# A change to a kernel

A Trainium2 kernel in raw Bass. Each change is traced through the code before it is run; then its result is given, and at the end why.

## The inputs

From the reference program:

~~~python
kernel_name = 'mk_xattn_seq_d2_seqx_r4_9b0c7c'
~~~

The reference program's inputs, by name, type and shape:

~~~text
x: float32 [16, 256, 256]
ctx_1024: float32 [16, 77, 256]
mask_BxS_ff1: float32 [16, 256]
L0_xattn_sa_wq: float32 [256, 256]
L0_xattn_sa_wk: float32 [256, 256]
L0_xattn_sa_wv: float32 [256, 256]
L0_xattn_sa_wo: float32 [256, 256]
L0_xattn_ca_wq: float32 [256, 256]
L0_xattn_ca_wk: float32 [256, 256]
L0_xattn_ca_wv: float32 [256, 256]
L0_xattn_ca_wo: float32 [256, 256]
L0_xattn_ff_w1: float32 [1024, 256]
L0_xattn_ff_b1: float32 [1024]
L0_xattn_ff_w2: float32 [256, 1024]
L0_xattn_ff_b2: float32 [256]
L0_xattn_ln1_g: float32 [256]
L0_xattn_ln1_b: float32 [256]
L0_xattn_ln2_g: float32 [256]
L0_xattn_ln2_b: float32 [256]
L0_xattn_ln3_g: float32 [256]
L0_xattn_ln3_b: float32 [256]
L1_xattn_Wq: float32 [256, 256]
L1_xattn_bq: float32 [256]
L1_xattn_Wk: float32 [256, 256]
L1_xattn_bk: float32 [256]
L1_xattn_Wv: float32 [256, 256]
L1_xattn_bv: float32 [256]
L1_xattn_Wg: float32 [512, 256]
L1_xattn_bg: float32 [256]
~~~

## The kernel

This version passes the check below. Parts that the changes do not touch are left out, as marked.

~~~python
from contextlib import ExitStack
import concourse.bass as bass
from concourse import mybir
F32 = mybir.dt.float32
F32R = mybir.dt.float32r
BF16 = mybir.dt.bfloat16
I32 = mybir.dt.int32
ACT = mybir.ActivationFunctionType
ALU = mybir.AluOpType
AX = mybir.AxisListType
P = 128
B = 16
S = 256
SC = 77
D = 256
H = 16
DH = D // H
F = 1024
KT = D // P
QT = S // P
NT = B * QT
FT = F // P
CT = B * SC
G = 4
SCALE = 1.0 / 16.0
MASK = -1e10
EPS = 1e-6
TINY = 1e-30
ROOT_BITS, ROOT_SLOPE, ROOT_SHIFT = float(0x5F1FFFF9), -0.703952253, 2.38924456 * 0.703952253
TERMS = [(0, 0), (0, 1), (0, 2), (1, 0), (1, 1), (2, 0)]
NTERM = len(TERMS)
KS = NTERM * DH
CB = 6
CCH = [(c * SC, min(CB, B - c) * SC) for c in range(0, B, CB)]
SCE = SC + 1
def f32(ap):
    return ap.bitcast(F32)
def atleast(eng, s, v):
    if not (isinstance(v, int) and v <= 0):
        eng.wait_ge(s, v)
class Sems:
# ... lines 42 to 49 left out
    def __call__(self, name):
        self.n += 1
        self.held.append(self.nc.alloc_semaphore(f"{name}_{self.n}"))
        return self.held[-1]
def mm3(pe, out, a, b, kts, start=True, stop=True):
    last = None
    seq = [(kt, x, y) for kt in kts for x, y in ((0, 0), (1, 0), (0, 1))]
    for n, (kt, x, y) in enumerate(seq):
        last = pe.matmul(out, a(x, kt), b(y, kt), start=start and n == 0, stop=stop and n == len(seq) - 1)
    return last
# ... lines 60 to 63 left out
        def _(pool):
            nc.gpsimd.memset(t.ident[:], 0.0).then_inc(zeroed, 1)
            nc.gpsimd.memset(t.identb[:], 0.0).then_inc(zeroed, 1)
            nc.gpsimd.memset(t.maskb[:], 0.0).then_inc(zeroed, 1)
            pool.wait_ge(zeroed, 3)
            for m in (t.ident, t.identb):
                nc.gpsimd.affine_select(out=m[:], in_=m[:], compare_op=ALU.not_equal, fill=1.0, base=0,
                                        pattern=[[-1, P]], channel_multiplier=1).then_inc(made, 1)
            nc.gpsimd.affine_select(out=t.maskb[:], in_=t.maskb[:], compare_op=ALU.is_ge, fill=MASK, base=0,
                                    pattern=[[0, G], [-1, P]], channel_multiplier=1).then_inc(made, 1)
def context_products(nc, ctx, sem, t, a, sw, d):
    sb = lambda n, s, ty: ctx.enter_context(nc.sbuf_tensor("x_" + n, s, ty))
    ps = lambda n: ctx.enter_context(nc.psum_tensor("x_" + n, [P, 512], F32))
    A = lambda n: a["L0_xattn_" + n]
    NC = len(CCH)
    NTOK = (CT + P - 1) // P
# ... lines 80 to 90 left out
    wqg = sb("wqg", [P, 2, KT, D], F32R)
    parts = sb("parts", [P, 3, B, KT, SC], BF16)
    rest = [sb(f"rest{i}", [P, 512], F32) for i in range(2)]
    fold = sb("fold", [P, B, 2, KT, SCE], F32R)
    vs = [sb(f"vs{i}", [P, H, 2 * DH], F32) for i in range(2)]
    vv = [sb(f"vv{i}", [P, 2, 2 * D], F32R) for i in range(2)]
    colv = sb("colv", [P, 4], F32)
    bgr, bvr = sb("bgr", [1, D], F32), sb("bvr", [1, D], F32)
    rowf, row = sb("rowf", [1, 2 * D], F32), sb("row", [1, 2, 2 * D], F32R)
    cb0 = sb("cb0", [1, 1], F32)
    cbf, cb = sb("cbf", [1, CT], F32), sb("cb", [1, B, 2, SCE], F32R)
    kps, tps, fps = [ps(f"k{i}") for i in range(2)], [ps(f"t{i}") for i in range(2)], [ps(f"f{i}") for i in range(2)]
    vps, vec = ps("v"), ps("vec")
    w_loaded = {n: sem("xw_" + n) for n in raw}
    small, c_loaded = sem("x_small"), [sem("x_ctx") for _ in range(NC)]
    names = ("pads", "ones", "ch", "cl", "wh", "wl", "k", "kp1", "kr", "kp2", "kp3", "wkq", "wkqh", "wkql", "a", "ah", "al", "w2", "w2h", "w2l", "wqg",
             "wqgh", "wqgl", "vec", "colv", "rowa", "rowb", "rowh", "rowl", "cb", "cbf", "cbh", "cbl", "vv", "vvh", "vvl", "vs", "vsc")
    (s_pads, s_ones, s_ch, s_cl, s_wh, s_wl, s_k, s_kp1, s_kr, s_kp2, s_kp3, s_wkq, s_wkqh, s_wkql, s_a, s_ah, s_al, s_w2, s_w2h, s_w2l, s_wqg,
     s_wqgh, s_wqgl, s_vec, s_colv, s_rowa, s_rowb, s_rowh, s_rowl, s_cb, s_cbf, s_cbh, s_cbl, s_vv, s_vvh, s_vvl, s_vs,
     s_vsc) = (sem("x_" + n) for n in names)
    k_stored, a_stored, g_stored, row_stored, cb_stored = (sem("x_stored_" + n) for n in ("k", "a", "g", "row", "cb"))
    vv_stored, vs_stored = [sem("x_vv_stored") for _ in range(2)], [sem("x_v_stored") for _ in range(2)]
# ... lines 113 to 116 left out
    two = lambda v: v[:].rearrange("p (k s) -> p k s", k=KT)
    byb = lambda v, c0, cn: v[:, c0:c0 + cn].rearrange("p (b s) -> p b s", s=SC)
    with nc.Block() as block:
        @block.sync
        def _(sp):
            src = a["ctxT"].rearrange("(k p) c -> p k c", p=P)
            for i, (c0, cn) in enumerate(CCH):
                sp.dma_start(cf[:, :, c0:c0 + cn], src[:, :, c0:c0 + cn]).then_inc(c_loaded[i], 16)
            for n, w in (("cwv", A("ca_wv")), ("wv", a["L1_xattn_Wv"]), ("wg1", a["L1_xattn_Wg"][0:D, :]), ("swq", A("sa_wq")),
                         ("swk", A("sa_wk")), ("swv", A("sa_wv")), ("swo", A("sa_wo"))):
                sp.dma_start(raw[n], lay(w)).then_inc(w_loaded[n], 16)
            for i in range(2):
                sp.dma_start(t.x[i][:], a["xT"][i].rearrange("(k p) s -> p k s", p=P)).then_inc(t.x_loaded[i], 16)
            for n, v in t.rows.items():
                sp.dma_start(v[:], A(n).partition_broadcast(P)).then_inc(small, 16)
            for n, v in t.cols.items():
                sp.dma_start(v[:], a[n + "_col"]).then_inc(small, 16)
            sp.dma_start(t.mask[:], a["maskT"]).then_inc(small, 16)
            for i in range(NTOK):
                r = rows_of(i)
                sp.wait_ge(s_vvl, i + 1)
                sp.dma_start(d.vv[i * P:i * P + r], f32(vv[i % 2][0:r].rearrange("p x c -> p (x c)"))).then_inc(vv_stored[i % 2], 16)
                sp.wait_ge(s_vsc, i + 1)
                sp.dma_start(d.vc[i * P:i * P + r], vs[i % 2][0:r].rearrange("p h c -> p (h c)")).then_inc(vs_stored[i % 2], 16)
            sp.wait_ge(s_wqgl, 1)
            sp.dma_start(d.wqg, f32(wqg[:].rearrange("p x k c -> p (x k c)"))).then_inc(g_stored, 16)
            sp.wait_ge(s_rowl, 1)
            sp.dma_start(d.row, f32(row[:].rearrange("o x c -> o (x c)"))).then_inc(row_stored, 16)
            sp.wait_ge(s_cbl, NC)
            sp.dma_start(d.cb, f32(cb[:].rearrange("o b x s -> o (b x s)"))).then_inc(cb_stored, 16)
            for v in t.x_loaded:
                sp.wait_ge(v, 16)
            for v in (k_stored, a_stored, g_stored, row_stored, cb_stored):
                sp.wait_ge(v, 16)
            for i in range(2):
                sp.wait_ge(vv_stored[i], 16 * (NTOK // 2))
                sp.wait_ge(vs_stored[i], 16 * (NTOK // 2))
            sp.wait_ge(small, 16 * (len(t.rows) + len(t.cols) + 1 + 2))
# ... lines 155 to 217 left out
        def _(act):
            for n, w in (("wkT", a["WkT"]), ("wqT", a["WqT"]), ("cwk", A("ca_wk")), ("wvT", a["WvT"]), ("wg2", a["L1_xattn_Wg"][D:2 * D, :])):
                act.dma_start(raw[n], lay(w)).then_inc(w_loaded[n], 16)
            act.dma_start(bgr[:], a["L1_xattn_bg"].unsqueeze(0)).then_inc(small, 16)
            act.dma_start(bvr[:], a["L1_xattn_bv"].unsqueeze(0)).then_inc(small, 16)
            def weight_high(i):
                n, hi, lo, s = split[i]
                act.wait_ge(w_loaded[n], 16)
                nc.scalar.activation(hi, raw[n], ACT.Copy, scale=s).then_inc(s_wh, 1)
            weight_high(0)
            for c, (c0, cn) in enumerate(CCH):
                act.wait_ge(c_loaded[c], 16)
                nc.scalar.activation(ch[:, :, c0:c0 + cn], cf[:, :, c0:c0 + cn], ACT.Copy).then_inc(s_ch, 1)
            for n in range(KT * NC):
                ot, c = divmod(n, NC)
                c0, cn = CCH[c]
                act.wait_ge(s_k, n + 1)
                nc.scalar.activation(parts[:, 0, c0 // SC:(c0 + cn) // SC, ot, :], byb(kps[n % 2], 0, cn), ACT.Copy).then_inc(s_kp1, 1)
                act.wait_ge(s_kr, n + 1)
                nc.scalar.activation(parts[:, 1, c0 // SC:(c0 + cn) // SC, ot, :], byb(rest[n % 2], 0, cn), ACT.Copy).then_inc(s_kp2, 1)
            act.wait_ge(s_wkq, 1)
            nc.scalar.activation(wkq[0][:], two(fps[0]), ACT.Copy, scale=SCALE).then_inc(s_wkqh, 1)
            act.wait_ge(s_w2, 1)
            nc.scalar.activation(wvv[0][:, :, D:2 * D], two(fps[1]), ACT.Copy).then_inc(s_w2h, 1)
            weight_high(1)
            weight_high(2)
            act.wait_ge(s_colv, 1)
            for n in range(KT * NC):
                ot, c = divmod(n, NC)
                c0, cn = CCH[c]
                act.wait_ge(s_a, n + 1)
                nc.scalar.activation(fold[:, c0 // SC:(c0 + cn) // SC, 0, ot, 0:SC], byb(kps[n % 2], 0, cn), ACT.Identity,
                                     bias=colv[:, ot:ot + 1]).then_inc(s_ah, 1)
            act.wait_ge(s_kp3, KT * NC)
            act.dma_start(d.kc.rearrange("p t b x -> p (t b x)"), parts[:].rearrange("p t b k s -> p (t b k s)")).then_inc(k_stored, 16)
            for c, (c0, cn) in enumerate(CCH):
                act.wait_ge(s_cbf, c + 1)
                nc.scalar.activation(cb[:, c0 // SC:(c0 + cn) // SC, 0, 0:SC], byb(cbf, c0, cn), ACT.Copy).then_inc(s_cbh, 1)
            act.wait_ge(s_rowb, 1)
            nc.scalar.activation(row[:, 0, :], rowf[:], ACT.Copy).then_inc(s_rowh, 1)
            act.wait_ge(s_wqg, 1)
            nc.scalar.activation(wqg[:, 0, :, :], two(fps[0]), ACT.Copy).then_inc(s_wqgh, 1)
            for i in range(NTOK):
                r = rows_of(i)
                act.wait_ge(s_vv, i + 1)
                atleast(act, vv_stored[i % 2], 16 * (i // 2))
                nc.scalar.activation(vv[i % 2][0:r, 0, :], tps[i % 2][0:r, :], ACT.Copy).then_inc(s_vvh, 1)
                if 3 + i < len(split):
                    weight_high(3 + i)
                if i == 1:
                    act.wait_ge(s_al, KT * NC)
                    act.wait_ge(s_pads, 2)
                    act.dma_start(d.fold.rearrange("p b x -> p (b x)"), f32(fold[:].rearrange("p b x k s -> p (b x k s)"))).then_inc(a_stored, 16)
        @block.vector
        def _(dve):
# ... lines 273 to 299 left out
            for n in range(KT * NC):
# ... lines 301 to 303 left out
                nc.vector.scalar_tensor_tensor(fold[:, c0 // SC:(c0 + cn) // SC, 1, ot, 0:SC], byb(kps[n % 2], 0, cn), colv[:, ot:ot + 1],
                                               f32(fold[:, c0 // SC:(c0 + cn) // SC, 0, ot, 0:SC]), ALU.add, ALU.subtract).then_inc(s_al, 1)
            for c, (c0, cn) in enumerate(CCH):
                dve.wait_ge(s_cb, c + 1)
                nc.vector.tensor_scalar(cbf[:, c0:c0 + cn], kps[c % 2][0:1, 0:cn], cb0[:], SCALE, ALU.add, ALU.mult).then_inc(s_cbf, 1)
            for c, (c0, cn) in enumerate(CCH):
                dve.wait_ge(s_cbh, c + 1)
                nc.vector.tensor_tensor(cb[:, c0 // SC:(c0 + cn) // SC, 1, 0:SC], byb(cbf, c0, cn), f32(cb[:, c0 // SC:(c0 + cn) // SC, 0, 0:SC]),
                                        ALU.subtract).then_inc(s_cbl, 1)
            dve.wait_ge(s_rowh, 1)
            nc.vector.tensor_tensor(row[:, 1, :], rowf[:], f32(row[:, 0, :]), ALU.subtract).then_inc(s_rowl, 1)
            dve.wait_ge(s_wqgh, 1)
            nc.vector.tensor_tensor(wqg[:, 1, :, :], two(fps[0]), f32(wqg[:, 0, :, :]), ALU.subtract).then_inc(s_wqgl, 1)
            dve.wait_ge(s_ones, 2)
            for i in range(NTOK):
# ... lines 319 to 327 left out
        def _(pool):
            for v in vs:
                nc.gpsimd.memset(v[:, :, DH:2 * DH], 1.0).then_inc(s_ones, 1)
            nc.gpsimd.memset(f32(fold[:, :, :, :, SC:SCE]), 0.0).then_inc(s_pads, 1)
            nc.gpsimd.memset(f32(cb[:, :, :, SC:SCE]), 0.0).then_inc(s_pads, 1)
            for n in range(KT * NC):
                ot, c = divmod(n, NC)
                c0, cn = CCH[c]
                pool.wait_ge(s_kp2, n + 1)
                nc.gpsimd.tensor_tensor(parts[:, 2, c0 // SC:(c0 + cn) // SC, ot, :], byb(rest[n % 2], 0, cn),
                                        parts[:, 1, c0 // SC:(c0 + cn) // SC, ot, :], ALU.subtract).then_inc(s_kp3, 1)
def cross_feed_forward(nc, ctx, sem, t, b1, b2, ln1, ln2, q_dram, d, w1_dram, w2_dram):
    sb = lambda n, s, d: ctx.enter_context(nc.sbuf_tensor("c_" + n, s, d))
    ps = lambda n: ctx.enter_context(nc.psum_tensor("c_" + n, [P, 512], F32))
    KX = KS + 2
    U, US = 8, 6
    NSTK, NPT, NHID = 3, 4, 3
    ST_LAG, AV_LAG, UP_LAG = 11, 13, 44
    groups = [range(0, 6), range(6, 11), range(11, 16)]
    z1, z2 = sb("z1", [P, QT, D], F32), sb("z2", [P, QT, D], F32)
    xh, xl = sb("xh", [P, KT, S], F32R), sb("xl", [P, KT, S], F32R)
# ... lines 349 to 358 left out
    on = sb("on", [P, 8, 2, DH], F32)
# ... lines 360 to 387 left out
    real = lambda b: 0 <= b < B
    two = lambda v: v[:].rearrange("p (k s) -> p k s", k=KT)
    with nc.Block() as block:
        @block.sync
        def _(sp):
            def store_parts(c):
                sp.wait_ge(s_p3, c + 1)
                sp.dma_start(q_dram[c].rearrange("t (p x) -> p t x", p=P),
                             parts[c % 2][:].rearrange("p t k s -> p t (k s)")).then_inc(stored[c % 2], 16)
            def load_keys(c):
                atleast(sp, s_st, U * (c - NSTK + 1))
                row = 0
                for n in (3, 2, 1):
                    for term in range(n):
                        sp.dma_start(sk[c % NSTK][row + term:row + n * DH:n].rearrange("r h s -> r (h s)"),
                                     d.kc[:, term, c].rearrange("(d e) x -> d e x", d=DH)).then_inc(stacked[c % NSTK], 16)
                    row += n * DH
            def load_values(c):
                atleast(sp, s_av, 4 * (c - NSTK + 1))
                sp.dma_start(vc[c % NSTK][:].rearrange("p h c -> p (h c)"), d.vc[c * SC:(c + 1) * SC]).then_inc(stacked[c % NSTK], 16)
            def load_queries(c):
                sp.wait_ge(stored[c % 2], 16 * (c // 2 + 1))
                src = q_dram[c].rearrange("t (d x) -> t d x", d=DH)
                row = 0
                for term, n in ((0, 3), (1, 2), (2, 1)):
                    sp.dma_start(sq[c % NSTK][row:row + n * DH].rearrange("r h s -> r (h s)"),
                                 src[term].unsqueeze(1).broadcast_to([DH, n, H * S])).then_inc(stacked[c % NSTK], 16)
                    row += n * DH
            for c in range(NSTK):
                load_keys(c)
                load_values(c)
            for c in range(B):
                store_parts(c)
                if c >= NSTK:
                    load_keys(c)
                    load_values(c)
                load_queries(c)
                if c in (1, 3):
                    w, src = ((raw_w1, w1_dram), (raw_w2, w2_dram))[c // 2]
                    sp.dma_start(w[:], src.rearrange("(k p) c -> p k c", p=P)).then_inc(loaded[c // 2], 16)
# ... lines 428 to 462 left out
            def scores(c, u):
                if not real(c) or u >= US:
                    return
                qt, heads = u // 3, groups[u % 3]
                n = US * c + u
                if u == 0:
                    pe.wait_ge(stacked[c % NSTK], 16 * 10 * (c // NSTK + 1))
                atleast(pe, s_max, n)
                for i, h in enumerate(heads):
                    last = mt(s_ps[:, i * SC:(i + 1) * SC], sq[c % NSTK][0:KS, h, qt * P:(qt + 1) * P],
                              sk[c % NSTK][0:KS, h, :], start=True, stop=True, skip_group_check=True)
                last.then_inc(s_s, 1)
# ... lines 475 to 605 left out
            def exps(g):
                if not real(g // U):
                    return
                act.wait_ge(s_st, g + 1)
                atleast(act, s_av, (g - NPT) // 2 + 1)
                nc.scalar.activation(pT[g % NPT][:], st_ps[0:SC, :], ACT.Exp).then_inc(s_exp, 1)
# ... lines 612 to 617 left out
            def weight_high(i):
                src, w, (hi, lo), k = pieces[i]
                act.wait_ge(loaded[w], 16)
                nc.scalar.activation(hi[:, k, :], src[:, k, :], ACT.Copy).then_inc(s_wh, 1)
# ... lines 622 to 695 left out
            def maxes(c, u):
                if not real(c) or u >= US:
                    return
                qt, heads = u // 3, groups[u % 3]
                dve.wait_ge(s_s, US * c + u + 1)
                if u == 0:
                    atleast(dve, s_mt, c - 1)
                nc.vector.tensor_reduce(nm[c % 2][:, QT * heads[0] + qt:QT * heads[-1] + qt + 1:QT],
                                        s_ps[:, 0:len(heads) * SC].rearrange("p (h k) -> p h k", k=SC),
                                        AX.X, ALU.max, negate=True).then_inc(s_max, 1)
# ... lines 706 to 915 left out
def self_attention(nc, ctx, sem, t, wq, wk, wv, wo, x_dram, xT_dram, qk_dram):
    sb = lambda n, s, d: ctx.enter_context(nc.sbuf_tensor("a_" + n, s, d))
    ps = lambda n, c: ctx.enter_context(nc.psum_tensor("a_" + n, [P, c], F32))
    KX = KS + 2
    PAIR_OF_ONES = 1.0 + 0x3F80 / 2.0 ** 23
    U = 12
    NU = U * B
    NSTK, NPT, NVP = 4, 6, 4
    ST_LAG, EXP_LAG, SEL_LAG, AV_LAG = 20, 21, 22, 25
    x = t.x
    xh = [sb(f"xh{i}", [P, KT, S], F32R) for i in range(2)]
    xl = [sb(f"xl{i}", [P, KT, S], F32R) for i in range(2)]
# ... lines 928 to 937 left out
    on = [sb(f"on{i}", [P, 8, 2, DH], F32) for i in range(2)]
# ... lines 939 to 958 left out
    real = lambda b: 0 <= b < B
# ... lines 960 to 970 left out
        def _(sp):
            def load_x(c):
                atleast(sp, s_xl, c - 1)
                sp.dma_start(x[c % 2][:], xT_dram[c].rearrange("(k p) s -> p k s", p=P)).then_inc(x_loaded[c % 2], 16)
            def store_parts(c):
                sp.wait_ge(s_p3, c + 1)
                sp.dma_start(qk_dram[c].rearrange("w t (p x) -> p (w t) x", p=P),
                             parts[c % 2][:].rearrange("p w t k s -> p (w t) (k s)")).then_inc(stored[c % 2], 16)
            def load_stacks(c):
                sp.wait_ge(stored[c % 2], 16 * (c // 2 + 1))
                atleast(sp, s_st, U * (c - NSTK + 1))
                q, k, done = sq[c % NSTK], sk[c % NSTK], stacked[c % NSTK]
                src = qk_dram[c].rearrange("w t (d x) -> w t d x", d=DH)
                row = 0
                for term, n in ((0, 3), (1, 2), (2, 1)):
                    sp.dma_start(q[row:row + n * DH].rearrange("r h s -> r (h s)"),
                                 src[0, term].unsqueeze(1).broadcast_to([DH, n, H * S])).then_inc(done, 16)
                    sp.dma_start(k[row:row + n * DH].rearrange("r h s -> r (h s)"),
                                 src[1, 0:n].rearrange("t d x -> d t x")).then_inc(done, 16)
                    row += n * DH
            for n in range(-2, B):
                if real(n + 4):
                    load_x(n + 4)
                if real(n + 2):
                    store_parts(n + 2)
                    load_stacks(n + 2)
                    if n == 4:
                        for w, src in t.next_weights:
                            sp.dma_start(w[:], src).then_inc(raw_loaded, 16)
                    sp.dma_start(t.res[:, QT * (n + 2):QT * (n + 2) + QT, :], x_dram[n + 2]).then_inc(res_loaded[n % 2], 16)
# ... lines 1001 to 1003 left out
            def scores(g):
                c, u = divmod(g, U)
                if not real(c):
                    return
                qt, heads, w = score_unit(u)
                if u == 0:
                    pe.wait_ge(stacked[c % NSTK], 16 * 6 * (c // NSTK + 1))
                atleast(pe, s_max, g - 1)
                out = s_ps[g % 2]
                diag = out[:].rearrange("p (h k) -> p h k", h=len(heads))[:, :, w - P:w]
                mt(diag, t.identb[:], t.maskb[:, 0:len(heads), :], start=True, stop=False, skip_group_check=True)
                for i, h in enumerate(heads):
                    last = mt(out[:, i * w:(i + 1) * w], sq[c % NSTK][0:KS, h, qt * P:(qt + 1) * P], sk[c % NSTK][0:KS, h, 0:w],
                              start=False, stop=True, skip_group_check=True)
                last.then_inc(s_s, 1)
# ... lines 1019 to 1139 left out
            def exps(g):
                if not real(g // U):
                    return
                act.wait_ge(s_st, g + 1)
                atleast(act, s_av, (g - NPT) // 3 + 1)
                nc.scalar.activation(pT[g % NPT][:], st_ps[g % 2][:], ACT.Exp).then_inc(s_exp, 1)
# ... lines 1146 to 1174 left out
            def maxes(g):
                c, u = divmod(g, U)
                if not real(c):
                    return
                qt, heads, w = score_unit(u)
                dve.wait_ge(s_s, g + 1)
                if u == 0:
                    atleast(dve, s_mt, c - 1)
                nc.vector.tensor_reduce(nm[c % 2][:, QT * heads[0] + qt:QT * heads[-1] + qt + 1:QT],
                                        s_ps[g % 2][:].rearrange("p (h k) -> p h k", h=len(heads)),
                                        AX.X, ALU.max, negate=True).then_inc(s_max, 1)
# ... lines 1186 to 1324 left out
def gated_attention(nc, ctx, sem, t, d, ln, out):
    sb = lambda n, s, ty: ctx.enter_context(nc.sbuf_tensor("g_" + n, s, ty))
    gamma, beta = ln
    ps = lambda n, c: ctx.enter_context(nc.psum_tensor("g_" + n, [P, c], F32))
    ND = 3
    xh = [sb(f"xh{i}", [P, KT, S], F32R) for i in range(3)]
    xl = [sb(f"xl{i}", [P, KT, S], F32R) for i in range(3)]
    fold = [sb(f"fold{i}", [P, 2, KT, SCE], F32R) for i in range(ND)]
    vv = [sb(f"vv{i}", [SCE, 2, 2 * D], F32R) for i in range(ND)]
    cb = sb("cb", [1, B, 2, SCE], F32R)
    wqg = sb("wqg", [P, 2, KT, D], F32R)
    onef, one = sb("onef", [1, P], F32), sb("one", [1, P], F32R)
    z = [sb(f"z{i}", [P, QT, D], F32) for i in range(2)]
    nmr = sb("nmr", [P, NT], F32)
    half_mask = sb("half_mask", [P, NT], F32)
    p_sb = [sb(f"p{i}", [P, QT, SCE], F32) for i in range(2)]
    nmax, sums, rec = sb("nmax", [P, QT], F32), sb("sums", [P, QT], F32), sb("rec", [P, QT], F32)
    pth, ptl = sb("pth", [SCE, QT, P], F32R), sb("ptl", [SCE, QT, P], F32R)
    gate = [sb(f"gate{i}", [P, QT, D], F32) for i in range(2)]
    gated = [sb(f"gated{i}", [P, QT, D], F32) for i in range(2)]
    fin = [sb(f"fin{i}", [P, QT, D], F32) for i in range(2)]
    ht = [ps(f"ht{i}", 512) for i in range(2)]
    sc, pt = ps("sc", 512), ps("pt", 512)
    xo = [ps(f"xo{i}", QT * 2 * D) for i in range(2)]
    names = ("nmr", "half", "onef", "one", "pad", "z", "zg", "h", "ht", "xh", "xl", "sc", "max", "exp", "rec", "p", "pt", "pth", "ptl", "gates", "xo", "fact", "gated", "fin")
    (s_nmr, s_half, s_onef, s_one, s_pad, s_z, s_zg, s_h, s_ht, s_xh, s_xl, s_sc, s_max, s_exp, s_rec, s_p, s_pt, s_pth, s_ptl, s_gates, s_xo, s_fact, s_gated, s_fin) = (sem("g_" + n) for n in names)
    w_loaded, row_loaded = sem("g_weights"), sem("g_row")
    f_loaded, v_loaded = [sem("g_fold") for _ in range(ND)], [sem("g_values") for _ in range(ND)]
    stored = [sem("out_stored") for _ in range(2)]
    steps = range(-3, B + 3)
    real = lambda b: 0 <= b < B
    two = lambda v: v[:].rearrange("p (k s) -> p k s", k=KT)
    with nc.Block() as block:
        @block.sync
        def _(sp):
            def load(c):
                atleast(sp, s_sc, c - ND + 1)
                sp.dma_start(f32(fold[c % ND][:].rearrange("p x k s -> p (x k s)")), d.fold[:, c]).then_inc(f_loaded[c % ND], 16)
                atleast(sp, s_xo, c - ND + 1)
                sp.dma_start(f32(vv[c % ND][0:SC].rearrange("p x c -> p (x c)")), d.vv[c * SC:(c + 1) * SC]).then_inc(v_loaded[c % ND], 16)
            def store(c):
                sp.wait_ge(s_fin, c + 1)
                sp.dma_start(out[c], fin[c % 2][:]).then_inc(stored[c % 2], 16)
            for c in range(ND):
                load(c)
            for c in range(B):
                if c + ND < B:
                    load(c + ND)
                store(c)
            for i in range(2):
                sp.wait_ge(stored[i], 16 * (B // 2))
        @block.tensor
        def _(pe):
            mt = nc.tensor.matmul
            def turn_h(c):
                if not real(c):
                    return
                pe.wait_ge(s_h, c + 1)
                atleast(pe, s_xl, c - 1)
                for kt in range(KT):
                    for qt in range(QT):
                        last = nc.tensor.transpose(ht[c % 2][:, kt * S + qt * P:kt * S + (qt + 1) * P],
                                                   t.res[:, QT * c + qt, kt * P:(kt + 1) * P], t.ident[:])
                last.then_inc(s_ht, 1)
            def scores(c):
                if not real(c):
                    return
                if c == 0:
                    pe.wait_ge(w_loaded, 16 * 2)
                    pe.wait_ge(s_one, 1)
                pe.wait_ge(s_xl, c + 1)
                pe.wait_ge(f_loaded[c % ND], 16 * (c // ND + 1))
                atleast(pe, s_exp, c)
                for qt in range(QT):
                    o = sc[:, qt * SCE:(qt + 1) * SCE]
                    mm3(nc.tensor, o, lambda x, kt: (xh, xl)[x][c % 3][:, kt, qt * P:(qt + 1) * P], lambda y, kt: fold[c % ND][:, y, kt, :], range(KT),
                        stop=False)
                    mt(o, one[:], cb[:, c, 0, :], start=False, stop=False)
                    last = mt(o, one[:], cb[:, c, 1, :], start=False, stop=True)
                last.then_inc(s_sc, 1)
            def turn_p(c):
                if not real(c):
                    return
                pe.wait_ge(s_p, c + 1)
                atleast(pe, s_ptl, c)
                for qt in range(QT):
                    last = nc.tensor.transpose(pt[0:SCE, qt * P:(qt + 1) * P], p_sb[c % 2][:, qt, :], t.ident[:])
                last.then_inc(s_pt, 1)
            def gates(c):
                if not real(c):
                    return
                atleast(pe, s_gated, c - 1)
                for qt in range(QT):
                    last = mm3(nc.tensor, xo[c % 2][:, qt * 2 * D + D:(qt + 1) * 2 * D], lambda x, kt: (xh, xl)[x][c % 3][:, kt, qt * P:(qt + 1) * P],
                               lambda y, kt: wqg[:, y, kt, :], range(KT))
                last.then_inc(s_gates, 1)
            def mix(c):
                if not real(c):
                    return
                if c == 0:
                    pe.wait_ge(row_loaded, 16 * ND)
                pe.wait_ge(s_ptl, c + 1)
                pe.wait_ge(v_loaded[c % ND], 16 * (c // ND + 1))
                for qt in range(QT):
                    for i, (x, y) in enumerate(((0, 0), (1, 0), (0, 1))):
                        last = mt(xo[c % 2][:, qt * 2 * D:(qt + 1) * 2 * D], (pth, ptl)[x][:, qt, :], vv[c % ND][:, y, :], start=False, stop=i == 2,
                                  skip_group_check=True)
                last.then_inc(s_xo, 1)
            for n in steps:
                mix(n - 2)
                scores(n)
                turn_p(n - 1)
                turn_h(n + 1)
                gates(n - 1)
        @block.scalar
        def _(act):
            act.dma_start(f32(wqg[:].rearrange("p x k c -> p (x k c)")), d.wqg).then_inc(w_loaded, 16)
            act.dma_start(f32(cb[:].rearrange("o b x s -> o (b x s)")), d.cb).then_inc(w_loaded, 16)
            for v in vv:
                act.dma_start(f32(v[SC:SCE].rearrange("p x c -> p (x c)")), d.row).then_inc(row_loaded, 16)
            def normed(c):
                if not real(c):
                    return
                atleast(act, s_zg, c - 1)
                for qt in range(QT):
                    n = QT * c + qt
                    last = nc.scalar.activation(z[c % 2][:, qt, :], t.res[:, n, :], ACT.Identity, scale=t.rstd[:, n:n + 1], bias=nmr[:, n:n + 1])
                last.then_inc(s_z, 1)
            def x_high(c):
                if not real(c):
                    return
                act.wait_ge(s_ht, c + 1)
                atleast(act, s_gates, c - 2)
                nc.scalar.activation(xh[c % 3][:], two(ht[c % 2]), ACT.Copy).then_inc(s_xh, 1)
            def exps(c):
                if not real(c):
                    return
                act.wait_ge(s_max, c + 1)
                atleast(act, s_pt, c - 1)
                for qt in range(QT):
                    last = nc.scalar.activation(p_sb[c % 2][:, qt, 0:SC], sc[:, qt * SCE:qt * SCE + SC], ACT.Exp, bias=nmax[:, qt:qt + 1],
                                                accum_out=sums[:, qt:qt + 1])
                last.then_inc(s_exp, 1)
            def p_high(c):
                if not real(c):
                    return
                act.wait_ge(s_pt, c + 1)
                atleast(act, s_xo, c)
                nc.scalar.activation(pth[:], pt[0:SCE, 0:S].rearrange("p (q s) -> p q s", q=QT), ACT.Copy).then_inc(s_pth, 1)
            def gate_tanh(c):
                if not real(c):
                    return
                act.wait_ge(s_xo, c + 1)
                atleast(act, s_gated, c - 1)
                nc.scalar.activation(gate[c % 2][:], xo[c % 2][:].rearrange("p (q c) -> p q c", q=QT)[:, :, D:2 * D], ACT.Tanh, scale=0.5).then_inc(s_fact, 1)
            act.wait_ge(s_nmr, 1)
            act.wait_ge(s_onef, 1)
            nc.scalar.activation(one[:], onef[:], ACT.Copy).then_inc(s_one, 1)
            for n in steps:
                gate_tanh(n - 2)
                exps(n)
                p_high(n - 1)
                x_high(n + 1)
                normed(n + 3)
        @block.vector
        def _(dve):
            def maxes(c):
                if not real(c):
                    return
                dve.wait_ge(s_sc, c + 1)
                nc.vector.tensor_reduce(nmax[:], sc[:, 0:QT * SCE].rearrange("p (q k) -> p q k", q=QT)[:, :, 0:SC], AX.X, ALU.max,
                                        negate=True).then_inc(s_max, 1)
            def shares(c):
                if not real(c):
                    return
                dve.wait_ge(s_exp, c + 1)
                nc.vector.reciprocal(rec[:], sums[:]).then_inc(s_rec, 1)
                dve.wait_ge(s_rec, c + 1)
                nc.vector.tensor_tensor(p_sb[c % 2][:, :, 0:SC], p_sb[c % 2][:, :, 0:SC], rec[:].unsqueeze(2).broadcast_to([P, QT, SC]),
                                        ALU.mult).then_inc(s_p, 1)
            def x_low(c):
                if not real(c):
                    return
                dve.wait_ge(s_xh, c + 1)
                nc.vector.tensor_tensor(xl[c % 3][:], two(ht[c % 2]), f32(xh[c % 3][:]), ALU.subtract).then_inc(s_xl, 1)
            def p_low(c):
                if not real(c):
                    return
                dve.wait_ge(s_pth, c + 1)
                nc.vector.tensor_tensor(ptl[:], pt[0:SCE, 0:S].rearrange("p (q s) -> p q s", q=QT), f32(pth[:]), ALU.subtract).then_inc(s_ptl, 1)
            def gate_x(c):
                if not real(c):
                    return
                dve.wait_ge(s_fact, c + 1)
                atleast(dve, s_fin, c - 1)
                nc.vector.scalar_tensor_tensor(gated[c % 2][:], gate[c % 2][:], 1.0, xo[c % 2][:].rearrange("p (q c) -> p q c", q=QT)[:, :, 0:D],
                                               ALU.add, ALU.mult).then_inc(s_gated, 1)
            def finish(c):
                if not real(c):
                    return
                dve.wait_ge(s_gated, c + 1)
                dve.wait_ge(s_h, c + 1)
                atleast(dve, stored[c % 2], 16 * (c // 2))
                for qt in range(QT):
                    n = QT * c + qt
                    last = nc.vector.scalar_tensor_tensor(fin[c % 2][:, qt, :], gated[c % 2][:, qt, :], half_mask[:, n:n + 1], t.res[:, n, :],
                                                          ALU.mult, ALU.add)
                last.then_inc(s_fin, 1)
            nc.vector.scalar_tensor_tensor(nmr[:], t.mv[:, :, 0], -1.0, t.rstd[:], ALU.mult, ALU.mult).then_inc(s_nmr, 1)
            nc.vector.memset(onef[:], 1.0).then_inc(s_onef, 1)
            for v in p_sb:
                nc.vector.memset(v[:, :, SC:SCE], 1.0).then_inc(s_pad, 1)
            nc.vector.tensor_scalar(half_mask[:], t.mask[:], 0.5, None, ALU.mult).then_inc(s_half, 1)
            dve.wait_ge(s_half, 1)
            for n in steps:
                maxes(n)
                gate_x(n - 2)
                shares(n)
                p_low(n - 1)
                x_low(n + 1)
                finish(n - 2)
        @block.gpsimd
        def _(pool):
            def scaled(c):
                if not real(c):
                    return
                pool.wait_ge(s_z, c + 1)
                nc.gpsimd.tensor_tensor(z[c % 2][:], z[c % 2][:], gamma.unsqueeze(1).broadcast_to([P, QT, D]), ALU.mult).then_inc(s_zg, 1)
                pool.wait_ge(s_zg, c + 1)
                nc.gpsimd.tensor_tensor(t.res[:, QT * c:QT * c + QT, :], z[c % 2][:], beta.unsqueeze(1).broadcast_to([P, QT, D]), ALU.add).then_inc(s_h, 1)
            for n in steps:
                scaled(n + 2)
class Tensors:
    pass
def program(nc, a, out):
    with ExitStack() as whole:
        sem = Sems(nc)
        run = sem.stage
        def sb(name, shape, dt, ctx=whole):
            return ctx.enter_context(nc.sbuf_tensor(name, shape, dt))
# ... lines 1565 to 1573 left out
        qk_dram = nc.dram_tensor("qk_parts", (B, 2, 3, DH * H * S), BF16).ap()
        q_dram = nc.dram_tensor("q_parts", (B, 3, DH * H * S), BF16).ap()
        d.kc = nc.dram_tensor("kc_parts", (P, 3, B, KT * SC), BF16).ap()
        d.vc = nc.dram_tensor("vc_rows", (CT, H * 2 * DH), F32).ap()
        d.fold = nc.dram_tensor("fold_rows", (P, B, 2 * KT * SCE), F32).ap()
        d.vv = nc.dram_tensor("vv_rows", (CT, 4 * D), F32).ap()
        d.wqg = nc.dram_tensor("wqg_parts", (P, 2 * KT * D), F32).ap()
        d.row = nc.dram_tensor("bias_row", (1, 4 * D), F32).ap()
        d.cb = nc.dram_tensor("key_bias", (1, B * 2 * SCE), F32).ap()
        A = lambda n: a["L0_xattn_" + n]
        with ExitStack() as mid:
            t.next_split = [[sb(f"{n}{i}", [P, KT, D], F32R, mid) for i in range(2)] for n in ("ca_wq", "ca_wo")]
            t.next_scale = (SCALE, 1.0)
            with ExitStack() as ctx:
# ... lines 1588 to 1591 left out
                t.x_loaded = [whole.enter_context(nc.semaphore(f"x_first_{i}")) for i in range(2)]
# ... lines 1593 to 1602 left out
def kernel(**inputs):
# ... lines 1604 to 1625 left out
    for n, v in laid.items():
        arrays["in_" + n] = v
        aps[n] = nc.dram_tensor("in_" + n, v.shape, mybir.dt.from_np(v.dtype), kind="ExternalInput").ap()
    out = nc.dram_tensor("out", (B, S, D), F32, kind="ExternalOutput").ap()
# ... lines 1630 to 1632 left out
~~~

## The check

Each version is built for the chip and then run in the instruction-level simulator with its race detector on. The run must end, and the outputs must be finite and agree with the reference within bounds. A version can fail by a data race, a semaphore race, a deadlock, NaN or inf, wrong values, a read of memory that it has not written, or a refusal by the build. The simulator fills memory that was never written with NaN and refuses most reads of bytes that still belong to an earlier tile. The race detector takes semaphore waits and drains, with what follows from them, as order. Queue order serves between TensorE's matmuls and transposes, except in the row-tile case below; on another engine it does not order a compute instruction's write after an earlier compute instruction's read, whatever the distance. It also counts as data races, when nothing orders them, two engines on one PSUM bank and 32-partition quadrant, reads included; two matmuls from different row tiles of one tiling mode into one bank and quadrant; and two Pool instructions in which different Q7 cores both read or both write the same 16 partitions, the cores being counted from each operand's start partition. A wait on an engine's compute instruction covers its earlier compute instructions. Most reads of SBUF or PSUM bytes last written under another tensor's name are refused, padding included.

## Change 1, to the kernel above

~~~diff
--- before.py
+++ after.py
@@ -98,15 +98,15 @@
     bgr, bvr = sb("bgr", [1, D], F32), sb("bvr", [1, D], F32)
     rowf, row = sb("rowf", [1, 2 * D], F32), sb("row", [1, 2, 2 * D], F32R)
     cb0 = sb("cb0", [1, 1], F32)
-    cbf, cb = sb("cbf", [1, CT], F32), sb("cb", [1, B, 2, SCE], F32R)
+    cbf = sb("cbf", [1, CT], F32)
     kps, tps, fps = [ps(f"k{i}") for i in range(2)], [ps(f"t{i}") for i in range(2)], [ps(f"f{i}") for i in range(2)]
     vps, vec = ps("v"), ps("vec")
     w_loaded = {n: sem("xw_" + n) for n in raw}
     small, c_loaded = sem("x_small"), [sem("x_ctx") for _ in range(NC)]
     names = ("pads", "ones", "ch", "cl", "wh", "wl", "k", "kp1", "kr", "kp2", "kp3", "wkq", "wkqh", "wkql", "a", "ah", "al", "w2", "w2h", "w2l", "wqg",
-             "wqgh", "wqgl", "vec", "colv", "rowa", "rowb", "rowh", "rowl", "cb", "cbf", "cbh", "cbl", "vv", "vvh", "vvl", "vs", "vsc")
+             "wqgh", "wqgl", "vec", "colv", "rowa", "rowb", "rowh", "rowl", "cb", "cbf", "vv", "vvh", "vvl", "vs", "vsc")
     (s_pads, s_ones, s_ch, s_cl, s_wh, s_wl, s_k, s_kp1, s_kr, s_kp2, s_kp3, s_wkq, s_wkqh, s_wkql, s_a, s_ah, s_al, s_w2, s_w2h, s_w2l, s_wqg,
-     s_wqgh, s_wqgl, s_vec, s_colv, s_rowa, s_rowb, s_rowh, s_rowl, s_cb, s_cbf, s_cbh, s_cbl, s_vv, s_vvh, s_vvl, s_vs,
+     s_wqgh, s_wqgl, s_vec, s_colv, s_rowa, s_rowb, s_rowh, s_rowl, s_cb, s_cbf, s_vv, s_vvh, s_vvl, s_vs,
      s_vsc) = (sem("x_" + n) for n in names)
     k_stored, a_stored, g_stored, row_stored, cb_stored = (sem("x_stored_" + n) for n in ("k", "a", "g", "row", "cb"))
     vv_stored, vs_stored = [sem("x_vv_stored") for _ in range(2)], [sem("x_v_stored") for _ in range(2)]
@@ -142,8 +142,8 @@
             sp.dma_start(d.wqg, f32(wqg[:].rearrange("p x k c -> p (x k c)"))).then_inc(g_stored, 16)
             sp.wait_ge(s_rowl, 1)
             sp.dma_start(d.row, f32(row[:].rearrange("o x c -> o (x c)"))).then_inc(row_stored, 16)
-            sp.wait_ge(s_cbl, NC)
-            sp.dma_start(d.cb, f32(cb[:].rearrange("o b x s -> o (b x s)"))).then_inc(cb_stored, 16)
+            sp.wait_ge(s_cbf, NC)
+            sp.dma_start(d.cb, cbf[:]).then_inc(cb_stored, 16)
             for v in t.x_loaded:
                 sp.wait_ge(v, 16)
             for v in (k_stored, a_stored, g_stored, row_stored, cb_stored):
@@ -250,9 +250,6 @@
                                      bias=colv[:, ot:ot + 1]).then_inc(s_ah, 1)
             act.wait_ge(s_kp3, KT * NC)
             act.dma_start(d.kc.rearrange("p t b x -> p (t b x)"), parts[:].rearrange("p t b k s -> p (t b k s)")).then_inc(k_stored, 16)
-            for c, (c0, cn) in enumerate(CCH):
-                act.wait_ge(s_cbf, c + 1)
-                nc.scalar.activation(cb[:, c0 // SC:(c0 + cn) // SC, 0, 0:SC], byb(cbf, c0, cn), ACT.Copy).then_inc(s_cbh, 1)
             act.wait_ge(s_rowb, 1)
             nc.scalar.activation(row[:, 0, :], rowf[:], ACT.Copy).then_inc(s_rowh, 1)
             act.wait_ge(s_wqg, 1)
@@ -266,7 +263,7 @@
                     weight_high(3 + i)
                 if i == 1:
                     act.wait_ge(s_al, KT * NC)
-                    act.wait_ge(s_pads, 2)
+                    act.wait_ge(s_pads, 1)
                     act.dma_start(d.fold.rearrange("p b x -> p (b x)"), f32(fold[:].rearrange("p b x k s -> p (b x k s)"))).then_inc(a_stored, 16)
         @block.vector
         def _(dve):
@@ -306,10 +303,6 @@
             for c, (c0, cn) in enumerate(CCH):
                 dve.wait_ge(s_cb, c + 1)
                 nc.vector.tensor_scalar(cbf[:, c0:c0 + cn], kps[c % 2][0:1, 0:cn], cb0[:], SCALE, ALU.add, ALU.mult).then_inc(s_cbf, 1)
-            for c, (c0, cn) in enumerate(CCH):
-                dve.wait_ge(s_cbh, c + 1)
-                nc.vector.tensor_tensor(cb[:, c0 // SC:(c0 + cn) // SC, 1, 0:SC], byb(cbf, c0, cn), f32(cb[:, c0 // SC:(c0 + cn) // SC, 0, 0:SC]),
-                                        ALU.subtract).then_inc(s_cbl, 1)
             dve.wait_ge(s_rowh, 1)
             nc.vector.tensor_tensor(row[:, 1, :], rowf[:], f32(row[:, 0, :]), ALU.subtract).then_inc(s_rowl, 1)
             dve.wait_ge(s_wqgh, 1)
@@ -329,7 +322,6 @@
             for v in vs:
                 nc.gpsimd.memset(v[:, :, DH:2 * DH], 1.0).then_inc(s_ones, 1)
             nc.gpsimd.memset(f32(fold[:, :, :, :, SC:SCE]), 0.0).then_inc(s_pads, 1)
-            nc.gpsimd.memset(f32(cb[:, :, :, SC:SCE]), 0.0).then_inc(s_pads, 1)
             for n in range(KT * NC):
                 ot, c = divmod(n, NC)
                 c0, cn = CCH[c]
@@ -1329,11 +1321,11 @@
     ND = 3
     xh = [sb(f"xh{i}", [P, KT, S], F32R) for i in range(3)]
     xl = [sb(f"xl{i}", [P, KT, S], F32R) for i in range(3)]
-    fold = [sb(f"fold{i}", [P, 2, KT, SCE], F32R) for i in range(ND)]
+    GS = D + SCE
+    wf = [sb(f"wf{i}", [P, 2, KT, GS], F32R) for i in range(ND)]
     vv = [sb(f"vv{i}", [SCE, 2, 2 * D], F32R) for i in range(ND)]
-    cb = sb("cb", [1, B, 2, SCE], F32R)
-    wqg = sb("wqg", [P, 2, KT, D], F32R)
-    onef, one = sb("onef", [1, P], F32), sb("one", [1, P], F32R)
+    cb = sb("cb", [P, B, SC], F32)
+    s_sb = sb("s_sb", [P, QT, SC], F32)
     z = [sb(f"z{i}", [P, QT, D], F32) for i in range(2)]
     nmr = sb("nmr", [P, NT], F32)
     half_mask = sb("half_mask", [P, NT], F32)
@@ -1343,23 +1335,24 @@
     gate = [sb(f"gate{i}", [P, QT, D], F32) for i in range(2)]
     gated = [sb(f"gated{i}", [P, QT, D], F32) for i in range(2)]
     fin = [sb(f"fin{i}", [P, QT, D], F32) for i in range(2)]
-    ht = [ps(f"ht{i}", 512) for i in range(2)]
-    sc, pt = ps("sc", 512), ps("pt", 512)
-    xo = [ps(f"xo{i}", QT * 2 * D) for i in range(2)]
-    names = ("nmr", "half", "onef", "one", "pad", "z", "zg", "h", "ht", "xh", "xl", "sc", "max", "exp", "rec", "p", "pt", "pth", "ptl", "gates", "xo", "fact", "gated", "fin")
-    (s_nmr, s_half, s_onef, s_one, s_pad, s_z, s_zg, s_h, s_ht, s_xh, s_xl, s_sc, s_max, s_exp, s_rec, s_p, s_pt, s_pth, s_ptl, s_gates, s_xo, s_fact, s_gated, s_fin) = (sem("g_" + n) for n in names)
-    w_loaded, row_loaded = sem("g_weights"), sem("g_row")
+    ht, pt = ps("ht", 512), ps("pt", 512)
+    gs = [ps(f"gs{i}", QT * 512) for i in range(2)]
+    xo = [ps(f"xo{i}", 512) for i in range(2)]
+    names = ("nmr", "half", "pad", "z", "zg", "h", "ht", "xh", "xl", "gs", "biased", "max", "exp", "rec", "p", "pt", "pth", "ptl", "xo", "fact", "gated", "fin")
+    (s_nmr, s_half, s_pad, s_z, s_zg, s_h, s_ht, s_xh, s_xl, s_gs, s_biased, s_max, s_exp, s_rec, s_p, s_pt, s_pth, s_ptl, s_xo, s_fact, s_gated, s_fin) = (sem("g_" + n) for n in names)
+    w_loaded, b_loaded, row_loaded = sem("g_weights"), sem("g_key_bias"), sem("g_row")
     f_loaded, v_loaded = [sem("g_fold") for _ in range(ND)], [sem("g_values") for _ in range(ND)]
     stored = [sem("out_stored") for _ in range(2)]
     steps = range(-3, B + 3)
     real = lambda b: 0 <= b < B
     two = lambda v: v[:].rearrange("p (k s) -> p k s", k=KT)
+    halves = lambda v: v[:].rearrange("p (q c) -> p q c", q=QT)
     with nc.Block() as block:
         @block.sync
         def _(sp):
             def load(c):
-                atleast(sp, s_sc, c - ND + 1)
-                sp.dma_start(f32(fold[c % ND][:].rearrange("p x k s -> p (x k s)")), d.fold[:, c]).then_inc(f_loaded[c % ND], 16)
+                atleast(sp, s_gs, c - ND + 1)
+                sp.dma_start(f32(wf[c % ND][:, :, :, D:GS]), d.fold[:, c].rearrange("p (x k s) -> p x k s", x=2, k=KT)).then_inc(f_loaded[c % ND], 16)
                 atleast(sp, s_xo, c - ND + 1)
                 sp.dma_start(f32(vv[c % ND][0:SC].rearrange("p x c -> p (x c)")), d.vv[c * SC:(c + 1) * SC]).then_inc(v_loaded[c % ND], 16)
             def store(c):
@@ -1380,28 +1373,24 @@
                 if not real(c):
                     return
                 pe.wait_ge(s_h, c + 1)
-                atleast(pe, s_xl, c - 1)
+                atleast(pe, s_xl, c)
                 for kt in range(KT):
                     for qt in range(QT):
-                        last = nc.tensor.transpose(ht[c % 2][:, kt * S + qt * P:kt * S + (qt + 1) * P],
+                        last = nc.tensor.transpose(ht[:, kt * S + qt * P:kt * S + (qt + 1) * P],
                                                    t.res[:, QT * c + qt, kt * P:(kt + 1) * P], t.ident[:])
                 last.then_inc(s_ht, 1)
-            def scores(c):
-                if not real(c):
-                    return
-                if c == 0:
-                    pe.wait_ge(w_loaded, 16 * 2)
-                    pe.wait_ge(s_one, 1)
+            def gates_and_scores(c):
+                if not real(c):
+                    return
+                if c < ND:
+                    pe.wait_ge(w_loaded, 16 * (c + 1))
                 pe.wait_ge(s_xl, c + 1)
                 pe.wait_ge(f_loaded[c % ND], 16 * (c // ND + 1))
-                atleast(pe, s_exp, c)
+                atleast(pe, s_fact, c - 1)
                 for qt in range(QT):
-                    o = sc[:, qt * SCE:(qt + 1) * SCE]
-                    mm3(nc.tensor, o, lambda x, kt: (xh, xl)[x][c % 3][:, kt, qt * P:(qt + 1) * P], lambda y, kt: fold[c % ND][:, y, kt, :], range(KT),
-                        stop=False)
-                    mt(o, one[:], cb[:, c, 0, :], start=False, stop=False)
-                    last = mt(o, one[:], cb[:, c, 1, :], start=False, stop=True)
-                last.then_inc(s_sc, 1)
+                    last = mm3(nc.tensor, halves(gs[c % 2])[:, qt, 0:GS], lambda x, kt: (xh, xl)[x][c % 3][:, kt, qt * P:(qt + 1) * P],
+                               lambda y, kt: wf[c % ND][:, y, kt, :], range(KT), stop=False)
+                last.then_inc(s_gs, 1)
             def turn_p(c):
                 if not real(c):
                     return
@@ -1410,14 +1399,6 @@
                 for qt in range(QT):
                     last = nc.tensor.transpose(pt[0:SCE, qt * P:(qt + 1) * P], p_sb[c % 2][:, qt, :], t.ident[:])
                 last.then_inc(s_pt, 1)
-            def gates(c):
-                if not real(c):
-                    return
-                atleast(pe, s_gated, c - 1)
-                for qt in range(QT):
-                    last = mm3(nc.tensor, xo[c % 2][:, qt * 2 * D + D:(qt + 1) * 2 * D], lambda x, kt: (xh, xl)[x][c % 3][:, kt, qt * P:(qt + 1) * P],
-                               lambda y, kt: wqg[:, y, kt, :], range(KT))
-                last.then_inc(s_gates, 1)
             def mix(c):
                 if not real(c):
                     return
@@ -1425,21 +1406,26 @@
                     pe.wait_ge(row_loaded, 16 * ND)
                 pe.wait_ge(s_ptl, c + 1)
                 pe.wait_ge(v_loaded[c % ND], 16 * (c // ND + 1))
+                atleast(pe, s_gated, c - 1)
                 for qt in range(QT):
-                    for i, (x, y) in enumerate(((0, 0), (1, 0), (0, 1))):
-                        last = mt(xo[c % 2][:, qt * 2 * D:(qt + 1) * 2 * D], (pth, ptl)[x][:, qt, :], vv[c % ND][:, y, :], start=False, stop=i == 2,
+                    shares = ((0, 0), (1, 0), (0, 1))
+                    for i, (x, y) in enumerate(shares):
+                        mt(xo[c % 2][:, qt * D:(qt + 1) * D], (pth, ptl)[x][:, qt, :], vv[c % ND][:, y, 0:D], start=i == 0, stop=i == 2,
+                           skip_group_check=True)
+                    for i, (x, y) in enumerate(shares):
+                        last = mt(halves(gs[c % 2])[:, qt, 0:D], (pth, ptl)[x][:, qt, :], vv[c % ND][:, y, D:2 * D], start=False, stop=i == 2,
                                   skip_group_check=True)
                 last.then_inc(s_xo, 1)
             for n in steps:
                 mix(n - 2)
-                scores(n)
+                gates_and_scores(n)
                 turn_p(n - 1)
                 turn_h(n + 1)
-                gates(n - 1)
         @block.scalar
         def _(act):
-            act.dma_start(f32(wqg[:].rearrange("p x k c -> p (x k c)")), d.wqg).then_inc(w_loaded, 16)
-            act.dma_start(f32(cb[:].rearrange("o b x s -> o (b x s)")), d.cb).then_inc(w_loaded, 16)
+            for v in wf:
+                act.dma_start(f32(v[:, :, :, 0:D]), d.wqg.rearrange("p (x k c) -> p x k c", x=2, k=KT)).then_inc(w_loaded, 16)
+            act.dma_start(cb[:].rearrange("p b s -> p (b s)"), d.cb[0].partition_broadcast(P)).then_inc(b_loaded, 16)
             for v in vv:
                 act.dma_start(f32(v[SC:SCE].rearrange("p x c -> p (x c)")), d.row).then_inc(row_loaded, 16)
             def normed(c):
@@ -1454,15 +1440,15 @@
                 if not real(c):
                     return
                 act.wait_ge(s_ht, c + 1)
-                atleast(act, s_gates, c - 2)
-                nc.scalar.activation(xh[c % 3][:], two(ht[c % 2]), ACT.Copy).then_inc(s_xh, 1)
+                atleast(act, s_gs, c - 2)
+                nc.scalar.activation(xh[c % 3][:], two(ht), ACT.Copy).then_inc(s_xh, 1)
             def exps(c):
                 if not real(c):
                     return
                 act.wait_ge(s_max, c + 1)
                 atleast(act, s_pt, c - 1)
                 for qt in range(QT):
-                    last = nc.scalar.activation(p_sb[c % 2][:, qt, 0:SC], sc[:, qt * SCE:qt * SCE + SC], ACT.Exp, bias=nmax[:, qt:qt + 1],
+                    last = nc.scalar.activation(p_sb[c % 2][:, qt, 0:SC], s_sb[:, qt, :], ACT.Exp, bias=nmax[:, qt:qt + 1],
                                                 accum_out=sums[:, qt:qt + 1])
                 last.then_inc(s_exp, 1)
             def p_high(c):
@@ -1476,10 +1462,8 @@
                     return
                 act.wait_ge(s_xo, c + 1)
                 atleast(act, s_gated, c - 1)
-                nc.scalar.activation(gate[c % 2][:], xo[c % 2][:].rearrange("p (q c) -> p q c", q=QT)[:, :, D:2 * D], ACT.Tanh, scale=0.5).then_inc(s_fact, 1)
+                nc.scalar.activation(gate[c % 2][:], halves(gs[c % 2])[:, :, 0:D], ACT.Tanh, scale=0.5).then_inc(s_fact, 1)
             act.wait_ge(s_nmr, 1)
-            act.wait_ge(s_onef, 1)
-            nc.scalar.activation(one[:], onef[:], ACT.Copy).then_inc(s_one, 1)
             for n in steps:
                 gate_tanh(n - 2)
                 exps(n)
@@ -1491,9 +1475,14 @@
             def maxes(c):
                 if not real(c):
                     return
-                dve.wait_ge(s_sc, c + 1)
-                nc.vector.tensor_reduce(nmax[:], sc[:, 0:QT * SCE].rearrange("p (q k) -> p q k", q=QT)[:, :, 0:SC], AX.X, ALU.max,
-                                        negate=True).then_inc(s_max, 1)
+                if c == 0:
+                    dve.wait_ge(b_loaded, 16)
+                dve.wait_ge(s_gs, c + 1)
+                atleast(dve, s_exp, c)
+                nc.vector.tensor_tensor(s_sb[:], halves(gs[c % 2])[:, :, D:D + SC], cb[:, c, :].unsqueeze(1).broadcast_to([P, QT, SC]),
+                                        ALU.add).then_inc(s_biased, 1)
+                dve.wait_ge(s_biased, c + 1)
+                nc.vector.tensor_reduce(nmax[:], s_sb[:], AX.X, ALU.max, negate=True).then_inc(s_max, 1)
             def shares(c):
                 if not real(c):
                     return
@@ -1506,7 +1495,7 @@
                 if not real(c):
                     return
                 dve.wait_ge(s_xh, c + 1)
-                nc.vector.tensor_tensor(xl[c % 3][:], two(ht[c % 2]), f32(xh[c % 3][:]), ALU.subtract).then_inc(s_xl, 1)
+                nc.vector.tensor_tensor(xl[c % 3][:], two(ht), f32(xh[c % 3][:]), ALU.subtract).then_inc(s_xl, 1)
             def p_low(c):
                 if not real(c):
                     return
@@ -1517,7 +1506,7 @@
                     return
                 dve.wait_ge(s_fact, c + 1)
                 atleast(dve, s_fin, c - 1)
-                nc.vector.scalar_tensor_tensor(gated[c % 2][:], gate[c % 2][:], 1.0, xo[c % 2][:].rearrange("p (q c) -> p q c", q=QT)[:, :, 0:D],
+                nc.vector.scalar_tensor_tensor(gated[c % 2][:], gate[c % 2][:], 1.0, halves(xo[c % 2]),
                                                ALU.add, ALU.mult).then_inc(s_gated, 1)
             def finish(c):
                 if not real(c):
@@ -1531,7 +1520,6 @@
                                                           ALU.mult, ALU.add)
                 last.then_inc(s_fin, 1)
             nc.vector.scalar_tensor_tensor(nmr[:], t.mv[:, :, 0], -1.0, t.rstd[:], ALU.mult, ALU.mult).then_inc(s_nmr, 1)
-            nc.vector.memset(onef[:], 1.0).then_inc(s_onef, 1)
             for v in p_sb:
                 nc.vector.memset(v[:, :, SC:SCE], 1.0).then_inc(s_pad, 1)
             nc.vector.tensor_scalar(half_mask[:], t.mask[:], 0.5, None, ALU.mult).then_inc(s_half, 1)
@@ -1579,7 +1567,7 @@
         d.vv = nc.dram_tensor("vv_rows", (CT, 4 * D), F32).ap()
         d.wqg = nc.dram_tensor("wqg_parts", (P, 2 * KT * D), F32).ap()
         d.row = nc.dram_tensor("bias_row", (1, 4 * D), F32).ap()
-        d.cb = nc.dram_tensor("key_bias", (1, B * 2 * SCE), F32).ap()
+        d.cb = nc.dram_tensor("key_bias", (1, CT), F32).ap()
         A = lambda n: a["L0_xattn_" + n]
         with ExitStack() as mid:
             t.next_split = [[sb(f"{n}{i}", [P, KT, D], F32R, mid) for i in range(2)] for n in ("ca_wq", "ca_wo")]
~~~

### Trace

1. The hunks, in order.
- context_products: `cb` leaves SBUF; `s_cbh`, `s_cbl` removed.
- SP stores `cbf` to `d.cb` after `s_cbf >= NC`.
- ACT and DVE high/low copies of `cb` removed; `s_pads` wait 2 → 1; Pool's second pad memset removed.
- gated_attention: `fold`, `wqg` merge into `wf[i]` of shape [P,2,KT,334] (GS = 256+78); `cb` becomes [P,B,SC] F32; new `s_sb`; `one`, `onef` go.
- PSUM: one `ht`, `pt`, `gs[0..1]` of 1024 columns, `xo[0..1]` of 512.
- New semaphores `s_gs`, `s_biased`, `b_loaded`.
- `load` writes `wf[..., D:GS]`, waits on `s_gs`.
- `turn_h` uses one `ht`, waits `s_xl >= c`.
- `gates_and_scores` replaces `scores` and `gates`; waits `w_loaded >= 16*(c+1)` for c < 3, `s_fact >= c-1`.
- `mix` writes `xo` and accumulates into `gs`; waits `s_gated >= c-1`.
- ACT: three DMAs of `d.wqg` on `w_loaded`, a broadcast of `d.cb` on `b_loaded`.
- `x_high`, `x_low` read `ht`; `exps` reads `s_sb`; `gate_tanh` reads `gs`; `maxes` adds `cb`; `gate_x` reads `xo`.
- `d.cb` becomes (1, CT).

2. context_products. DVE writes `cbf[:, c0:c0 + cn]` for CCH = (0,462), (462,462), (924,308), which covers CT = 1232; `s_cbf` ends at 3 = NC. `sp.wait_ge(s_cbf, NC)` orders the store, and both sides are [1,1232]. `s_pads` now has one increment, the `fold` memset, and the wait is 1. The removed blocks take with them ACT's waits on `s_cbf` and DVE's waits on `s_cbh`. ACT's next accesses are `row`, `fps[0]` and `tps`, each behind its own wait (`s_rowb`, `s_wqg`, `s_vv`). DVE's next reads wait on `s_rowh` and `s_wqgh`. Whether a TensorE instruction relied on ACT's `s_cbf` wait indirectly lies in lines left out.

3. Space and operands. PSUM banks: ht 1, pt 1, gs 2×2, xo 2×1, total 8 of 8. `halves(gs)[:, qt, 0:334]` is 334 fp32 columns at the start of bank qt, within one bank. In SBUF, `wf` takes 3 × 2·2·334·4 = 16032 B per partition against 3744 + 4096 before, and `cb` shrinks from 9984 to 4928 B. The growth is small. The new `tensor_tensor` in `maxes` has one PSUM input and one SBUF input, which is legal for VectorE.

4. The loads on `w_loaded`. ACT issues
`for v in wf: act.dma_start(f32(v[:, :, :, 0:D]), d.wqg...).then_inc(w_loaded, 16)`
three times back to back, with no wait between them. The semaphore goes from 0 to 48. TensorE waits
`if c < ND: pe.wait_ge(w_loaded, 16 * (c + 1))`,
so 16 at c = 0, 32 at c = 1 and 48 at c = 2. Does the value 16 mean that `wf[0]` has landed? The Trainium skill, in "DMA: Bandwidth & Descriptors", states that each DMA engine adds its own +1, that completion is not FIFO per issuing engine, and that with two DMAs in flight on one semaphore a later DMA's early completions can fill the count of an earlier one. All three loads are in flight together. A count of 16 can therefore be made from parts of the `wf[0]`, `wf[1]` and `wf[2]` loads, and likewise 32. Only 48 is unambiguous. The old code waited for `16 * 2`, the full total of its two loads, and `mix` waits for `16 * ND` on `row_loaded`, also a full total.

Does another wait before `gates_and_scores(0)` close it? It waits on `s_xl >= 1`, which comes through `x_high(0)` on ACT, issued after the DMAs. Issue is not completion of a DMA. `f_loaded[0]` covers only columns D:GS from SP's queue. No engine waits on `w_loaded` apart from these lines. The waits at 16 and 32 can be met by different increments: a semaphore race, with the read of `wf[0][:, y, kt, 0:256]` behind it unordered.

5. `ht` as a single bank. `turn_h(c)` waits `s_xl >= c`, so `x_low(c-1)` is done; that waited `s_xh >= c`, which covers ACT's read too. c = 0 skips, c = 1 waits 1, c = 15 waits 15. ACT's read of `ht` and DVE's read are ordered by `dve.wait_ge(s_xh, c + 1)`. For deadlock: PE runs `turn_h(n+1)` in step n and needs `x_low(n)`, which DVE runs in step n-1 after `x_high(n)` of ACT's step n-1. No cycle forms.

6. `gs[c % 2]` through one batch. The order is: PE write (`s_gs`), DVE read in `maxes` after `s_gs >= c+1`, PE accumulation in `mix(c)`, ACT read in `gate_tanh(c)` after `s_xo >= c+1`. Is `mix(c)` after DVE's read? `mix` waits `s_ptl >= c+1`, and `p_low(c)` comes later than `maxes(c)` on DVE, so that wait covers it. Reuse: `gates_and_scores(c)` waits `s_fact >= c-1`, meaning `gate_tanh(c-2)` is done (c = 2 waits 1, c = 15 waits 14). PE's step n issues `mix(n-2)` first, ACT's step n starts with `gate_tanh(n-2)`, so the wait can be met. DVE's `maxes(c+2)` against ACT's `gate_tanh(c)` on the same banks is ordered through `s_fact` then `s_gs`.

7. Written-bits. The Trainium skill, in "PSUM — Partial Sum Buffer", says a first matmul clears the bits of its whole bank and that the hardware allows a synchronised read in mid-group. Each qt has its own `gs` bank; the first `mm3` matmul has start, columns 0:334 are set, and `mix` adds onto 0:256. In `xo[c % 2]`, one bank, qt 0's three matmuls finish before qt 1's start clears the bits, and the data stays. The interleaved `gs` matmuls go to other banks. `xo` holds values (`vv` 0:D), `gs` the gate (`vv` D:2D plus `wqg`), matching the old layout. `atleast(pe, s_gated, c - 1)` orders the overwrite after `gate_x(c-2)`.

8. `s_sb`, `cb`, `wf`, `xh`. `maxes(c)` waits `b_loaded >= 16` at c = 0, a single DMA. `atleast(dve, s_exp, c)` puts the write of `s_sb` and `nmax` after `exps(c-1)`, which itself followed the previous reduce through `s_max`. `s_biased >= c+1` orders the same-engine read. `exps(c)` reads after `s_max >= c+1`. `load(c)` waits `s_gs >= c-2`, so batch c-3 has read that `wf` slot; its columns are disjoint from ACT's loads. Pad column 333 comes zeroed from `d.fold`. `x_high(c)` waits `s_gs >= c-2`, the last PE reader of `xh[c % 3]`; `x_low(c)` follows it through `s_xh`. The bias sum in fp32 equals the former high-plus-low sum.

9. Weighing. Steps 2, 3, 5, 6 and 8 close on printed lines. Step 4 does not: three concurrent DMAs increment `w_loaded` and TensorE waits at the partial values 16 and 32. This holds on every schedule, since no line orders the three completions, and it is met at the first `gates_and_scores`. The unordered read of `wf[0]` is its consequence and ranks second. The forecast is a failure by a semaphore race on `w_loaded`.

Verdict before the run: it fails with a semaphore race (chance of passing: 4 in 100).

### Result

The version failed with a semaphore race.

~~~text
SemaphoreRace: PE (I-14539) waits for semaphore $124 g_weights_193 >= 16, which can be met by Activation (I-15172) (incremented it to 16) and also by Activation (I-15174) (incremented it to 48): on hardware the wait may pass after either.
~~~

## Why change 1 failed

Another version passed the same check. Against the failing version:

~~~diff
--- before.py
+++ after.py
@@ -1340,7 +1340,7 @@
     xo = [ps(f"xo{i}", 512) for i in range(2)]
     names = ("nmr", "half", "pad", "z", "zg", "h", "ht", "xh", "xl", "gs", "biased", "max", "exp", "rec", "p", "pt", "pth", "ptl", "xo", "fact", "gated", "fin")
     (s_nmr, s_half, s_pad, s_z, s_zg, s_h, s_ht, s_xh, s_xl, s_gs, s_biased, s_max, s_exp, s_rec, s_p, s_pt, s_pth, s_ptl, s_xo, s_fact, s_gated, s_fin) = (sem("g_" + n) for n in names)
-    w_loaded, b_loaded, row_loaded = sem("g_weights"), sem("g_key_bias"), sem("g_row")
+    w_loaded, b_loaded, row_loaded = [sem("g_weights") for _ in range(ND)], sem("g_key_bias"), sem("g_row")
     f_loaded, v_loaded = [sem("g_fold") for _ in range(ND)], [sem("g_values") for _ in range(ND)]
     stored = [sem("out_stored") for _ in range(2)]
     steps = range(-3, B + 3)
@@ -1383,13 +1383,13 @@
                 if not real(c):
                     return
                 if c < ND:
-                    pe.wait_ge(w_loaded, 16 * (c + 1))
+                    pe.wait_ge(w_loaded[c], 16)
                 pe.wait_ge(s_xl, c + 1)
                 pe.wait_ge(f_loaded[c % ND], 16 * (c // ND + 1))
                 atleast(pe, s_fact, c - 1)
                 for qt in range(QT):
                     last = mm3(nc.tensor, halves(gs[c % 2])[:, qt, 0:GS], lambda x, kt: (xh, xl)[x][c % 3][:, kt, qt * P:(qt + 1) * P],
-                               lambda y, kt: wf[c % ND][:, y, kt, :], range(KT), stop=False)
+                               lambda y, kt: wf[c % ND][:, y, kt, :], range(KT))
                 last.then_inc(s_gs, 1)
             def turn_p(c):
                 if not real(c):
@@ -1423,8 +1423,8 @@
                 turn_h(n + 1)
         @block.scalar
         def _(act):
-            for v in wf:
-                act.dma_start(f32(v[:, :, :, 0:D]), d.wqg.rearrange("p (x k c) -> p x k c", x=2, k=KT)).then_inc(w_loaded, 16)
+            for v, done in zip(wf, w_loaded):
+                act.dma_start(f32(v[:, :, :, 0:D]), d.wqg.rearrange("p (x k c) -> p x k c", x=2, k=KT)).then_inc(done, 16)
             act.dma_start(cb[:].rearrange("p b s -> p (b s)"), d.cb[0].partition_broadcast(P)).then_inc(b_loaded, 16)
             for v in vv:
                 act.dma_start(f32(v[SC:SCE].rearrange("p x c -> p (x c)")), d.row).then_inc(row_loaded, 16)
~~~

ACT issues three loads back to back, `for v in wf: act.dma_start(f32(v[:, :, :, 0:D]), ...).then_inc(w_loaded, 16)`, which take `w_loaded` to 48. TensorE runs `pe.wait_ge(w_loaded, 16 * (c + 1))` for c < 3, at 16, 32 and 48. The message names the first: I-14539 waits for `g_weights_193 >= 16`, which I-15172 (to 16) and I-15174 (to 48), likely the `wf[0]` and `wf[2]` loads, can both meet, since no wait orders their completions.

The rule comes from the Trainium skill, "DMA: Bandwidth & Descriptors": each DMA engine adds its own +1, completion is not FIFO per issuing engine, and a later DMA's early completions can fill an earlier one's count, so each in-flight slot needs its own semaphore. The message agrees. The earlier kernel also shared `w_loaded`, between two loads, but waited for the full total `16 * 2`.

The repair makes `w_loaded` a list of `ND` semaphores, gives each load its own `done`, and waits `pe.wait_ge(w_loaded[c], 16)`. A count of 16 now means that the gate columns 0:D of `wf[c]` have landed, which is a cure, not a silenced check. The repair also drops `stop=False` from the `mm3` call, which does not touch `w_loaded`.

A chip is exposed too: that page reports stale reads on trn2 from a shared semaphore, so `mm3` could read gate weights that have not landed (not run for this kernel).

The trace in hindsight. Step 4 decided it: three loads in flight on `w_loaded`, total 48, partial waits at 16 and 32. The message names the wait at 16. Step 9 is wrong that step 2 closes on printed lines: step 2 left one doubt on left-out TensorE lines, an indirect reliance on ACT's removed `s_cbf` wait; the passing version keeps that removal and the race detector raised nothing. The trace's second-ranked fault, the unordered read of `wf[0]`, is absent from the passing version, where `w_loaded[c]` orders it. The pass also bears out steps 3, 5, 6 and 8 in the simulator, and step 7 except for its read in mid-group, since the passing version drops `stop=False` and so that read with the group left open was not tested by it; on a chip they are not run.

To carry over. When a change turns one load into several DMAs in flight on one semaphore, check every wait on that semaphore: a wait below the full total identifies no single DMA if an increment it did not count is ordered neither after the wait nor after the increments it counted, so there each destination needs its own semaphore or the wait must be for the total.
